# A change to a kernel

A Trainium2 kernel in raw Bass. Each change is traced through the code before it is run; then its result is given, and at the end why.

## The inputs

From the reference program:

~~~python
kernel_name = 'mk_decoder_postln_d1_seqx_r4_aee5e3'
~~~

The reference program's inputs, by name, type and shape:

~~~text
x: float32 [8, 256, 256]
ctx_1024: float32 [8, 256, 256]
L0_attn_A_log: float32 [256, 16]
L0_attn_W_B: float32 [16, 256]
L0_attn_W_C: float32 [256, 16]
L0_attn_D_skip: float32 [256]
L0_attn_log_dt: float32 [256]
L0_attn_W_in: float32 [512, 256]
L0_attn_b_in: float32 [512]
L0_attn_W_out: float32 [256, 256]
L0_attn_b_out: float32 [256]
L0_attn_ln_g: float32 [256]
L0_attn_ln_b: float32 [256]
L0_xattn_igate_w: float32 [8, 768]
L0_xattn_igate_b: float32 [8]
L0_xattn_fgate_w: float32 [8, 768]
L0_xattn_fgate_b: float32 [8]
L0_xattn_norm_w: float32 [256]
L0_ffn_gate_w: float32 [6, 256]
L0_ffn_gate_b: float32 [6]
L0_ffn_ew1: float32 [6, 256, 256]
L0_ffn_ew2: float32 [6, 256, 256]
L0_ffn_ew3: float32 [6, 256, 256]
L0_ffn_fc1: float32 [256, 256]
L0_ffn_fc2: float32 [256, 256]
L0_ffn_fc3: float32 [256, 256]
~~~

## The kernel

This version passes the check below. Parts that the changes do not touch are left out, as marked.

~~~python
import math
import concourse.bass as bass
from concourse import mybir
F32 = mybir.dt.float32
F32R = mybir.dt.float32r
BF16 = mybir.dt.bfloat16
I32 = mybir.dt.int32
ALU = mybir.AluOpType
ACT = mybir.ActivationFunctionType
X = mybir.AxisListType.X
P = 128
B, S, D = 8, 256, 256
T = B * S // P
KC = D // P
NG = 4
GT = T // NG
GN = GT * P
NS = 16
NH, DH = 8, 32
HG = P // DH
DV = DH + 1
NE = 6
EPS = 1e-5
LOG_FLOOR = -math.log(1e-8)
QK_SCALE = DH ** -0.5
MASKED = -1e30
C_LOGDT, C_DSKIP, C_BIN, C_LNG, C_LNB, C_ALOG, C_GB = 0, 2, 4, 8, 10, 12, 44
N_COLS = 46
def build(nc, x, ctx, ctx_t, cols, rows, win_t, wb_t, wc_t, wout_t, gates_t, moe_w, router_t, out):
    class Region:
        def __init__(self, start):
            self.at = start
        def __call__(self, name, shape, dt=F32):
            size = int(np_prod(shape[1:])) * (2 if dt == BF16 else 4)
            t = nc.alloc_sbuf_tensor_at(name, shape, dt, offset=self.at)
            self.at += (size + 31) // 32 * 32
            return t
    def np_prod(xs):
        n = 1
        for v in xs:
            n *= v
        return n
    keep = Region((nc.sbuf_base + 31) // 32 * 32)
    x_tm = keep("x_tm", [P, T, D])
    x1 = keep("x1", [P, T, D])
    xq_t = keep("xq_t", [P, KC, B * S])
    acc = keep("acc", [P, T, D])
# ... lines 48 to 51 left out
    ident = keep("ident", [P, P])
# ... lines 53 to 59 left out
    pow_e = keep("pow_e", [P, 16])
# ... lines 61 to 70 left out
    stats = keep("stats", [P, T, 6])
    mv = keep("mv", [P, T, 2])
    rstd = keep("rstd", [P, T])
# ... lines 74 to 142 left out
    fa = rr_("fa", [P, S])
# ... lines 144 to 149 left out
    mx = rr_("mx", [P, S])
    nmx = rr_("nmx", [P, S])
# ... lines 152 to 156 left out
    gm = rr_("gm", [P, 2, S], F32R)
# ... lines 158 to 187 left out
    ps = nc.alloc_psum_tensor("ps", [P, 8, 512], F32)
    apad = nc.dram_tensor("apad", [NS, 3 * P], F32).ap()
    gd = nc.dram_tensor("gd", [2, B, NH, S], F32).ap()
    md = nc.dram_tensor("md", [2, B, NH, NH, S], F32).ap()
    names = {}
    def sem(name):
        assert name not in names
        names[name] = nc.alloc_semaphore(name)
        return names[name]
    def wait(eng, s, n):
        if not isinstance(n, int) or n > 0:
            eng.wait_ge(s, n)
# ... lines 200 to 220 left out
    lns = [{k: sem(f"{k}_{i}") for k in ("stats", "aggr", "vareps", "rstd", "normed", "turned", "hi", "lo")}
           for i in range(2)]
# ... lines 223 to 229 left out
    s_gc, s_gs, s_gt, s_fa, s_fe, s_fl, s_em, s_e1, s_wx, s_gh, s_gl, s_tt, s_tok, s_gmd = (
        sem(n) for n in ("gates_copied", "gates_ordered", "gates_turned", "f_abs", "f_exp", "f_ln", "exp_neg_max",
                         "carry_weight", "key_weight", "gm_hi", "gm_lo", "rows_turned", "rows_copied", "gm_stored"))
    s_row_step = sem("row_step")
# ... lines 234 to 236 left out
     s_hw, s_r2) = (
# ... lines 238 to 250 left out
    U = 4 * (NE + 1)
    def tile_ps(bank, k):
        return ps[:, bank, k * P:(k + 1) * P]
    def gate_ps(t):
        return ps[:, 6, t * 2 * NH:(t + 1) * 2 * NH]
    block_cm = nc.Block()
    with block_cm as block:
        @block.sync
        def _(sp):
# ... lines 260 to 282 left out
            def load_k(i, b):
                for h in range(HG):
                    sp.dma_start(kbd[i][h * DH:(h + 1) * DH, :, h, :], cxv[:, :, h, bass.ds(b * S, S)])\
                        .then_inc(s_in[i], 16)
            def load_ctx_q(i, b):
                sp.dma_start(ctb[i][:], ctv[:, bass.ds(b * 2, 2), :]).then_inc(s_in[i], 16)
                sp.dma_start(qb[i][:], xq_t[:, :, bass.ds(b * S, S)]).then_inc(s_in[i], 16)
            def load_gates(i, b):
                sp.dma_start(decl[i][0:2 * NH, :].bitcast(F32),
                             bass.AP(gd.tensor, b * (NH * S), [[B * NH * S, 2], [S, NH], [1, S]])).then_inc(s_in[i], 16)
                sp.dma_start(decr[i][2 * NH:, :, :].rearrange("p h n -> p (h n)").bitcast(F32),
                             bass.AP(md.tensor, b * (NH * NH * S),
                                     [[B * NH * NH * S, 2], [NH * S, NH], [1, NH * S]])).then_inc(s_in[i], 16)
# ... lines 296 to 305 left out
                        .then_inc(s_oneh, 16)
            sp.wait_ge(s_yl, KC * NG)
            sp.wait_ge(s_o, 2 * NG)
            sp.wait_ge(s_q, KC * NG)
            for i in range(2):
                load_ctx_q(i, i)
            sp.wait_ge(s_gh, 2)
            sp.wait_ge(s_gl, 2)
            sp.dma_start(gd.rearrange("a b h n -> (a b h) n"), gm[:, 0, :].bitcast(F32)).then_inc(s_gmd, 16)
            sp.dma_start(bass.AP(md.tensor, 0, [[NH * NH * S, 2 * B], [NH * S + S, NH], [1, S]]),
                         gm[:, 1, :].bitcast(F32)).then_inc(s_gmd, 16)
            sp.wait_ge(s_gmd, 32)
            for i in range(2):
                load_gates(i, i)
            with sp.Fori(0, B // 2 - 1) as it:
                for i in range(2):
                    b = it * 2 + (i + 2)
                    sp.wait_ge(s_num, it * 8 + (i * 4 + 2))
                    load_k(i, b)
                    load_ctx_q(i, b)
# ... lines 326 to 330 left out
            for n in range(NG):
                sp.wait_ge(s_fout, GT * (n + 1))
                sp.dma_start(ov[:, n * GT:(n + 1) * GT, :], acc[:, n * GT:(n + 1) * GT, :]).then_inc(s_store, 16)
            sp.wait_ge(s_store, 16 * NG)
        @block.gpsimd
        def _(pool):
# ... lines 337 to 349 left out
            def rsqrt(eps_sem, n, lo, hi, src, done):
                pool.wait_ge(eps_sem, n)
                gp.tensor_tensor(src[:, lo:hi], src[:, lo:hi], pow_e[:, 0:hi - lo], ALU.pow).then_inc(done, 1)
# ... lines 353 to 392 left out
            def root_and_shift(n):
                rsqrt(s_ve1, n + 1, n * GT, (n + 1) * GT, rstd, s_rs1)
                pool.wait_ge(s_rs1, n + 1)
                gs = slice(n * GT, (n + 1) * GT)
                pool.wait_ge(s_neg, n + 1)
                gp.tensor_tensor(shift[:, gs], shift[:, gs], rstd[:, gs], ALU.mult).then_inc(s_shift, 1)
# ... lines 399 to 417 left out
            def values(b, i):
                pool.wait_ge(s_vm, b + 1)
                gp.tensor_tensor(vb[i][:, :, :, 0:DH],
                                 ctb[i][:, :, :].rearrange("p c (h d) -> p c h d", h=NH),
                                 vmean[:, :, :].unsqueeze(3).broadcast_to([P, 2, NH, DH]),
                                 ALU.subtract).then_inc(s_vb, 1)
                pool.wait_ge(s_vb, b + 1)
                wait(pool, s_st, b)
                gp.tensor_tensor(wv[:], vb[i][:, 0, :, :],
                                 tok[:, 3, bass.ds(b * NH, NH)].unsqueeze(2).broadcast_to([P, NH, DV]),
                                 ALU.mult).then_inc(s_wv, 1)
            def head_root(b):
                pool.wait_ge(s_var_step, b * 3 + 3)
                gp.tensor_tensor(rsd[:].rearrange("p a h -> p (a h)"), var[:].rearrange("p a h -> p (a h)"),
                                 pow_e[:, 0:2 * NH], ALU.pow).then_inc(s_rsd, 1)
            def residual(b):
                pool.wait_ge(s_hn, b + 1)
                hnv = hn[:].rearrange("p a h d -> p a (h d)")
                gp.tensor_tensor(hnv, hnv, norm_w_row.unsqueeze(1).broadcast_to([P, 2, D]), ALU.mult)\
                    .then_inc(s_hw, 1)
                pool.wait_ge(s_hw, b + 1)
                gp.tensor_tensor(x_tm[:, bass.ds(b * 2, 2), :], hnv, x1[:, bass.ds(b * 2, 2), :],
                                 ALU.add).then_inc(s_r2, 1)
            values(0, 0)
            values(1, 1)
            def pool_step(b, i, last=False):
                head_root(b - 1)
                if not last:
                    values(b + 1, 1 - i)
                residual(b - 1)
            with pool.Fori(0, B // 2 - 1) as it:
                pool_step(it * 2 + 1, 1)
                pool_step(it * 2 + 2, 0)
            pool_step(B - 1, 1, last=True)
            for n in range(2):
                rsqrt(lns[1]["vareps"], n + 1, n * GT, (n + 1) * GT, rstd, lns[1]["rstd"])
            head_root(B - 1)
            rsqrt(lns[1]["vareps"], 3, 2 * GT, 3 * GT, rstd, lns[1]["rstd"])
            residual(B - 1)
            rsqrt(lns[1]["vareps"], 4, 3 * GT, 4 * GT, rstd, lns[1]["rstd"])
            for u in range(U):
                e, n = divmod(u, 4)
                for f in range(KC):
                    pool.wait_ge(s_hh, KC * u + f + 1)
                    wait(pool, s_yr, 2 * (u - 1))
                    gp.tensor_tensor(hl[u % 2][:, f, :], hbuf[:, f, :], hh[u % 2][:, f, :].bitcast(F32),
                                     ALU.subtract).then_inc(s_hl, 1)
                if n == 1 and e < NE:
                    wait(pool, s_yr, 2 * 4 * e)
                    split_expert(pool, gp, nc, raw, wh, wl, s_raw, s_wh, s_wl, e + 1)
                if e == NE and n >= 1:
# ... lines 469 to 471 left out
        def _(act):
            sc = nc.scalar
            act.wait_ge(s_col, 16)
            sc.activation(dt[:], col[:, C_LOGDT:C_LOGDT + KC], ACT.Exp).then_inc(s_edt, 1)
            act.wait_ge(s_decay_step, 1)
            sc.activation(log_a[:], log_a[:], ACT.Exp).then_inc(s_ea, 1)
            act.wait_ge(s_decay_step, 4)
            sc.activation(half_pow[:, :, :, 1], log_a[:], ACT.Exp, scale=float(P)).then_inc(s_p128, 1)
            def powers(q):
                act.wait_ge(s_dmul, q + 1)
                v = decay_pow[:, 4 * q:4 * q + 4, :, :]
                sc.activation(v, v, ACT.Exp).then_inc(s_dexp, 1)
            def hi_parts(ln, n, first_bank, after=None):
                for c in range(KC):
                    act.wait_ge(ln["turned"], KC * n + c + 1)
                    sc.activation(xh[:, c, n * GN:(n + 1) * GN], ps[:, first_bank + c, :], ACT.Copy)\
                        .then_inc(ln["hi"], 1)
            def x_proj(n):
                for j in range(KC):
                    act.wait_ge(s_proj, KC * n + j + 1)
                    act.wait_ge(s_bin2, 1)
                    sc.activation(xq_t[:, j, n * GN:(n + 1) * GN], ps[:, 2 + j, :], ACT.Identity,
                                  bias=b_in2[:, j:j + 1]).then_inc(s_projc, 1)
            def gate_z(n, c):
                act.wait_ge(s_zp, KC * n + c + 1)
                sc.activation(z_t[:, c, n * GN:(n + 1) * GN], ps[:, 4 + c, :], ACT.Silu,
                              bias=b_in2[:, KC + c:KC + c + 1]).then_inc(s_zc, 1)
# ... lines 499 to 538 left out
            for n in range(NG + 2):
                if n < NG:
                    for c in range(KC):
                        act.wait_ge(s_y, KC * n + c + 1)
                        wait(act, s_o, 2 * (n - 1))
                        sc.activation(yh[n % 2][:, c, :], ybuf[n % 2][:, c, :], ACT.Copy).then_inc(s_yh, 1)
                if n >= 2:
                    act.wait_ge(s_shift, n - 1)
                    for t in range((n - 2) * GT, (n - 1) * GT):
                        sc.activation(x1[:, t, :], x_tm[:, t, :], ACT.Identity, bias=shift[:, t:t + 1],
                                      scale=rstd[:, t:t + 1]).then_inc(s_x1, 1)
                    for c in range(KC):
                        act.wait_ge(s_x1t, KC * (n - 2) + c + 1)
                        sc.activation(xq_t[:, c, (n - 2) * GN:(n - 1) * GN], ps[:, c, :], ACT.Copy).then_inc(s_q, 1)
            act.wait_ge(s_g, NG)
            sc.activation(small[:].rearrange("p t g -> p (t g)"), ps[:, 6, 0:T * 2 * NH], ACT.Copy)\
                .then_inc(s_gc, 1)
            act.wait_ge(s_gt, 1)
            sc.activation(fa[:], ps[:, 7, S:2 * S], ACT.Abs, bias=col[:, C_GB + 1:C_GB + 2]).then_inc(s_fa, 1)
            act.wait_ge(s_fa, 1)
            sc.activation(fe[:], fa[:], ACT.Exp, scale=-1.0).then_inc(s_fe, 1)
            act.wait_ge(s_fe, 1)
            sc.activation(fl[:], fe[:], ACT.Ln, bias=1.0).then_inc(s_fl, 1)
            act.wait_ge(s_row_step, 6)
            sc.activation(wx[:], g[:, 0:P], ACT.Exp, bias=nr127[:, 0:1]).then_inc(s_wx, 1)
            act.wait_ge(s_row_step, 5)
            sc.activation(e1[:], mx[:, P:S], ACT.Exp, scale=-1.0, bias=mx[:, P - 1:P]).then_inc(s_e1, 1)
            act.wait_ge(s_row_step, 8)
            sc.activation(em[:], mld[:], ACT.Exp, scale=-1.0).then_inc(s_em, 1)
            def act_step(b, i, first=False):
                def decay(gi):
                    g_ = b * 4 + gi
                    act.wait_ge(s_sc, g_ + 1)
                    wait(act, s_c, g_ - 1)
                    sc.activation(dec[:, gi % 2, :, :].rearrange("p h s -> p (h s)"), ps[:, gi % 2, :],
                                  ACT.Exp).then_inc(s_dec, 1)
                decay(0)
                decay(1)
                if not first:
                    square(b - 1, 1 - i)
                decay(2)
                decay(3)
                act.wait_ge(s_num, b * 4 + 2)
                sc.activation(nm[i][:, 0, :, :].rearrange("p h d -> p (h d)"), ps[:, 4, 0:NH * DV],
                              ACT.Copy).then_inc(s_n0, 1)
            def square(b, i):
                act.wait_ge(s_n0, b + 1)
                act.wait_ge(s_n1, b + 1)
                sc.activation(sq[:], nm[i][:, :, :, 0:DH], ACT.Square).then_inc(s_sq, 1)
            act_step(0, 0, first=True)
            with act.Fori(0, B // 2 - 1) as it:
                act_step(it * 2 + 1, 1)
                act_step(it * 2 + 2, 0)
            act_step(B - 1, 1)
            hi_parts(lns[1], 0, 6)
            square(B - 1, 1)
            def silu(u):
                for f in range(KC):
                    act.wait_ge(s_ab, KC * u + f + 1)
                    wait(act, s_h, KC * (u - 1) + f + 1)
                    sc.activation(sil[:, f, :], ps[:, 2 * f, :], ACT.Silu).then_inc(s_sil, 1)
                    act.wait_ge(s_h, KC * u + f + 1)
                    wait(act, s_yr, 2 * (u - 1))
                    sc.activation(hh[u % 2][:, f, :], hbuf[:, f, :], ACT.Copy).then_inc(s_hh, 1)
            hi_parts(lns[1], 1, 4)
            silu(0)
            hi_parts(lns[1], 2, 6)
            hi_parts(lns[1], 3, 6)
            for u in range(1, U):
                silu(u)
                if u == 3:
                    for n in range(NG):
                        act.wait_ge(s_lg, n + 1)
                        sc.activation(lgt[:, n * GN:(n + 1) * GN], ps[0:NE, 6 + n % 2, :], ACT.Copy)\
                            .then_inc(s_lgc, 1)
                elif u == 4:
                    act.wait_ge(s_gate, 1)
                    sc.activation(pe_[:], lg[:], ACT.Exp, scale=-1.0).then_inc(s_pexp, 1)
        @block.vector
        def _(dve):
            v = nc.vector
            def moments(n, src, sems, negate=False):
                st, ag, ve, rs_ = sems
                for t in range(n * GT, (n + 1) * GT):
                    v.bn_stats(stats[:, t, :], src[:, t, :]).then_inc(st, 1)
                for t in range(n * GT, (n + 1) * GT):
                    dve.wait_ge(st, t + 1)
                    v.bn_aggr(mv[:, t, :], stats[:, t, :]).then_inc(ag, 1)
                dve.wait_ge(ag, (n + 1) * GT)
                if negate:
                    v.tensor_scalar(shift[:, n * GT:(n + 1) * GT], mv[:, n * GT:(n + 1) * GT, 0], -1.0, None, ALU.mult)\
                        .then_inc(s_neg, 1)
                v.tensor_scalar(rstd[:, n * GT:(n + 1) * GT], mv[:, n * GT:(n + 1) * GT, 1], EPS, None,
                                ALU.add).then_inc(ve, 1)
            def normalise(n, src, sems, done_norm, dst):
                dve.wait_ge(sems[3], n + 1)
                for t in range(n * GT, (n + 1) * GT):
                    v.tensor_scalar(dst(t), src[:, t, :], mv[:, t, 0:1], rstd[:, t:t + 1],
                                    ALU.subtract, ALU.mult).then_inc(done_norm, 1)
            def stats_of(n, src, sems, done_norm, dst):
                moments(n, src, sems)
                normalise(n, src, sems, done_norm, dst)
# ... lines 641 to 656 left out
            def exponents(q):
                dims = [P, 4, KC, P]
                v.tensor_tensor(decay_pow[:, 4 * q:4 * q + 4, :, :],
                                tsteps[:].unsqueeze(1).unsqueeze(1).broadcast_to(dims),
                                log_a[:, :, 4 * q:4 * q + 4].rearrange("p c s -> p s c").unsqueeze(3)
                                .broadcast_to(dims), ALU.mult).then_inc(s_dmul, 1)
            def lo_parts(ln, n, first_bank):
                for c in range(KC):
                    dve.wait_ge(ln["hi"], KC * n + c + 1)
                    v.tensor_tensor(xl[:, c, n * GN:(n + 1) * GN], ps[:, first_bank + c, :],
                                    xh[:, c, n * GN:(n + 1) * GN].bitcast(F32), ALU.subtract)\
                        .then_inc(ln["lo"], 1)
            ln = lns[0]
            ln1_sems = (ln["stats"], ln["aggr"], ln["vareps"], ln["rstd"])
            def moments1(n):
                dve.wait_ge(s_x[n], 16)
                moments(n, x_tm, ln1_sems)
            def normalise1(n):
                normalise(n, x_tm, ln1_sems, ln["normed"], lambda t: x1[:, t, :])
# ... lines 676 to 720 left out
            for n in range(NG + 1):
# ... lines 722 to 733 left out
                if n >= 1:
                    m = n - 1
                    dve.wait_ge(s_x2b, m + 1)
                    for k in range(2):
                        dve.wait_ge(s_o, 2 * m + k + 1)
                        xt = x_tm[:, m * GT + 2 * k:m * GT + 2 * k + 2, :].rearrange("p t d -> p (t d)")
                        v.scalar_tensor_tensor(xt, xt, 2.0, ps[:, 2 + k, :], ALU.mult, ALU.add).then_inc(s_r, 1)
                    dve.wait_ge(s_r, 2 * n)
                    moments(m, x_tm, r1_sems, negate=True)
            dve.wait_ge(s_gc, 1)
            gv = small[:].rearrange("p (b c) (i h) -> p c i b h", c=2, i=2)
            for c in range(2):
                for dup in range(2):
                    v.tensor_copy(gsel[:, c, :, dup, :, :], gv[:, c, :, :, :]).then_inc(s_gs, 1)
            dve.wait_ge(s_gt, 1)
            dve.wait_ge(s_fa, 1)
            v.tensor_scalar(fm[:], ps[:, 7, S:2 * S], col[:, C_GB + 1:C_GB + 2], 0.0, ALU.add, ALU.min)\
                .then_inc(s_row_step, 1)
            dve.wait_ge(s_row_step, 1)
            dve.wait_ge(s_fl, 1)
            v.tensor_tensor(ls[:], fm[:], fl[:], ALU.subtract).then_inc(s_row_step, 1)
            dve.wait_ge(s_row_step, 2)
            v.tensor_tensor_scan(fcum[:], ones[:], ls[:], 0.0, ALU.mult, ALU.add).then_inc(s_row_step, 1)
            dve.wait_ge(s_row_step, 3)
            v.scalar_tensor_tensor(g[:], ps[:, 7, 0:S], col[:, C_GB:C_GB + 1], fcum[:], ALU.add, ALU.subtract)\
                .then_inc(s_row_step, 1)
            dve.wait_ge(s_row_step, 4)
            v.tensor_tensor_scan(mx[:], g[:], g[:], -3e38, ALU.max, ALU.max).then_inc(s_row_step, 1)
            dve.wait_ge(s_row_step, 5)
            v.tensor_scalar(nr127[:], mx[:, P - 1:P], -1.0, None, ALU.mult).then_inc(s_row_step, 1)
            v.tensor_scalar(nmx[:], mx[:], -1.0, None, ALU.mult).then_inc(s_row_step, 1)
            v.tensor_tensor(mld[:], fcum[:], mx[:], ALU.add).then_inc(s_row_step, 1)
            v.tensor_copy(gm[:, 0, :], g[:]).then_inc(s_gh, 1)
            dve.wait_ge(s_row_step, 7)
            v.tensor_copy(gm[:, 1, :], nmx[:]).then_inc(s_gh, 1)
            dve.wait_ge(s_gh, 2)
            H = B * NH
            v.tensor_tensor(gm[H:, 0, :], g[H:, :], gm[H:, 0, :].bitcast(F32), ALU.subtract).then_inc(s_gl, 1)
            v.tensor_tensor(gm[H:, 1, :], nmx[H:, :], gm[H:, 1, :].bitcast(F32), ALU.subtract).then_inc(s_gl, 1)
            dve.wait_ge(s_tt, 1)
            v.tensor_copy(tok[:, 0:3, :].rearrange("p k r -> p (k r)"), ps[:, 6, 0:3 * H]).then_inc(s_tok, 1)
            v.tensor_scalar(tok[:, 3, :], ps[:, 6, 3 * H:4 * H], QK_SCALE, None, ALU.mult).then_inc(s_tok, 1)
            def head_means(b, i):
                dve.wait_ge(s_in[i], (b + (2 - i)) * (B * 8) if not isinstance(b, int) else 128 * (b // 2 + 1))
                wait(dve, s_vm, b)
                v.tensor_reduce(vsum[:], ctb[i][:].rearrange("p c (h d) -> p c h d", h=NH), X, ALU.add)\
                    .then_inc(s_vs, 1)
                dve.wait_ge(s_vs, b + 1)
                wait(dve, s_vb, b)
                v.tensor_scalar(vmean[:], vsum[:], 1.0 / DH, None, ALU.mult).then_inc(s_vm, 1)
            def decayed(b, gi):
                g_ = b * 4 + gi
                dve.wait_ge(s_dec, g_ + 1)
                wait(dve, s_num, g_ - 3)
                v.scalar_tensor_tensor(cmat[:, gi, :, :].rearrange("p h s -> p (h s)"),
                                       ps[:, 2 + gi % 2, :], QK_SCALE,
                                       dec[:, gi % 2, :, :].rearrange("p h s -> p (h s)"),
                                       ALU.mult, ALU.mult).then_inc(s_c, 1)
            def mask_state(b):
                dve.wait_ge(s_st, b + 1)
                wait(dve, s_int, b)
                v.tensor_tensor(state[:].rearrange("p c h d -> p c (h d)"),
                                ps[:, 7, 0:2 * HG * DV].rearrange("p (c n) -> p c n", c=KC),
                                block_mask[:].rearrange("p h d -> p (h d)").unsqueeze(1)
                                .broadcast_to([P, KC, HG * DV]), ALU.mult).then_inc(s_sbd, 1)
            def carried(b):
                dve.wait_ge(s_int, b + 1)
                v.tensor_tensor(carry[:], ps[:, 6, 0:NH * DV].rearrange("p (h d) -> p h d", h=NH),
                                tok[:, 2, bass.ds(b * NH, NH)].unsqueeze(2).broadcast_to([P, NH, DV]),
                                ALU.mult).then_inc(s_car, 1)
            def normaliser(b, i):
                dve.wait_ge(s_car, b + 1)
                dve.wait_ge(s_num, b * 4 + 4)
                v.tensor_tensor(nm[i][:, 1, :, :].rearrange("p h d -> p (h d)"), ps[:, 5, 0:NH * DV],
                                carry[:].rearrange("p h d -> p (h d)"), ALU.add).then_inc(s_n1, 1)
                dve.wait_ge(s_n1, b + 1)
                dve.wait_ge(s_n0, b + 1)
                v.tensor_tensor(nrm[:], nm[i][:, :, :, DH], tok[:, 0:2, bass.ds(b * NH, NH)], ALU.max)\
                    .then_inc(s_norm_step, 1)
                dve.wait_ge(s_norm_step, b * 5 + 1)
                v.scalar_tensor_tensor(nrm[:], nm[i][:, :, :, DH], -1.0, nrm[:], ALU.mult, ALU.max)\
                    .then_inc(s_norm_step, 1)
                dve.wait_ge(s_norm_step, b * 5 + 2)
                v.tensor_scalar(nrm[:], nrm[:], 1e-6, None, ALU.add).then_inc(s_norm_step, 1)
                dve.wait_ge(s_norm_step, b * 5 + 3)
                v.reciprocal(rec[:], nrm[:]).then_inc(s_norm_step, 1)
                dve.wait_ge(s_norm_step, b * 5 + 4)
                v.tensor_tensor(rec2[:], rec[:], rec[:], ALU.mult).then_inc(s_norm_step, 1)
            def variance(b):
                dve.wait_ge(s_sq, b + 1)
                v.tensor_reduce(ssum[:], sq[:], X, ALU.add).then_inc(s_var_step, 1)
                dve.wait_ge(s_var_step, b * 3 + 1)
                dve.wait_ge(s_norm_step, b * 5 + 5)
                v.tensor_tensor(ssum[:], ssum[:], rec2[:], ALU.mult).then_inc(s_var_step, 1)
                dve.wait_ge(s_var_step, b * 3 + 2)
                v.tensor_scalar(var[:], ssum[:], 1.0 / DH, EPS, ALU.mult, ALU.add).then_inc(s_var_step, 1)
            def head_norm(b, i):
                dve.wait_ge(s_rsd, b + 1)
                v.tensor_tensor(rr[:], rsd[:], rec[:], ALU.mult).then_inc(s_rr, 1)
                dve.wait_ge(s_rr, b + 1)
                v.tensor_tensor(hn[:], nm[i][:, :, :, 0:DH], rr[:].unsqueeze(3).broadcast_to([P, 2, NH, DH]),
                                ALU.mult).then_inc(s_hn, 1)
            def dve_step(b, i, first=False, last=False):
                decayed(b, 0)
                decayed(b, 1)
                if not first:
                    normaliser(b - 1, 1 - i)
                mask_state(b)
                decayed(b, 2)
                if not first:
                    variance(b - 1)
                decayed(b, 3)
                carried(b)
                if not last and not first:
                    head_means(b + 1, 1 - i)
                if not first:
                    head_norm(b - 1, 1 - i)
            dve.wait_ge(s_tok, 2)
            head_means(0, 0)
            head_means(1, 1)
            dve_step(0, 0, first=True)
            with dve.Fori(0, B // 2 - 1) as it:
                dve_step(it * 2 + 1, 1)
                dve_step(it * 2 + 2, 0)
            dve_step(B - 1, 1, last=True)
            ln = lns[1]
            ln_sems = (ln["stats"], ln["aggr"], ln["vareps"], ln["rstd"])
            def moments2(n):
                dve.wait_ge(s_r2, 2 * (n + 1))
                moments(n, x_tm, ln_sems)
            def normalise2(n):
                normalise(n, x_tm, ln_sems, ln["normed"], lambda t: acc[:, t, :])
            def hidden(u):
                for f in range(KC):
                    dve.wait_ge(s_sil, KC * u + f + 1)
                    wait(dve, s_hl, KC * (u - 1) + f + 1)
                    v.tensor_tensor(hbuf[:, f, :], sil[:, f, :], ps[:, 2 * f + 1, :], ALU.mult).then_inc(s_h, 1)
            def accumulate(u):
                e, n = divmod(u, 4)
                for k in range(GT):
                    t = n * GT + k
                    dve.wait_ge(s_yr, 2 * u + k // 2 + 1)
                    y = ps[:, 4 + k // 2, (k % 2) * D:(k % 2 + 1) * D]
                    if e == 0:
                        v.tensor_tensor(acc[:, t, :], y, acc[:, t, :], ALU.add).then_inc(s_acc, 1)
                    else:
                        dve.wait_ge(s_acc, GT * (u - 4) + k + 1)
                        v.scalar_tensor_tensor(acc[:, t, :], y, ge[:, t, e - 1:e], acc[:, t, :],
                                               ALU.mult, ALU.add).then_inc(s_acc, 1)
                if e == NE:
                    dve.wait_ge(s_acc, GT * (u + 1))
                    stats_of(n, acc, (s_fst, s_fag, s_fve, s_frs), s_fout, lambda t: acc[:, t, :])
            bc = [P, T, NE]
            step = [0]
            def then(ins):
                step[0] += 1
                ins.then_inc(s_gate, 1)
                dve.wait_ge(s_gate, step[0])
            def add_gate_bias():
                dve.wait_ge(s_lg, NG + 1)
                then(v.tensor_tensor(lg[:], ps[:, 7, 0:T * NE].rearrange("p (t e) -> p t e", t=T),
                                     gate_b_row.unsqueeze(1).broadcast_to(bc), ALU.add))
# ... lines 896 to 899 left out
                def pick(p, m, onehot_out):
                    then(v.tensor_reduce(m[:], p[:], X, ALU.max))
                    then(v.tensor_tensor(eq[:], p[:], m[:].unsqueeze(2).broadcast_to(bc), ALU.is_equal))
                    then(v.tensor_tensor(kk[:], eq[:], prio[:].unsqueeze(1).broadcast_to(bc), ALU.mult))
                    then(v.tensor_reduce(km[:], kk[:], X, ALU.max))
                    then(v.tensor_tensor(onehot_out[:], kk[:], km[:].unsqueeze(2).broadcast_to(bc), ALU.is_equal))
# ... lines 906 to 908 left out
                then(v.tensor_tensor(oh1[:], oh1[:], oh2[:], ALU.add))
                then(v.tensor_tensor(oh1[:], oh1[:], pr[:], ALU.mult))
                then(v.tensor_tensor(m1[:], m1[:], m2[:], ALU.add))
                then(v.tensor_scalar(m1[:], m1[:], 1e-8, None, ALU.add))
                then(v.reciprocal(rw[:], m1[:]))
                then(v.tensor_tensor(ge[:], oh1[:], rw[:].unsqueeze(2).broadcast_to(bc), ALU.mult))
            moments2(0)
            moments2(1)
            normalise2(0)
            normalise2(1)
            lo_parts(ln, 0, 6)
            normaliser(B - 1, 1)
            lo_parts(ln, 1, 4)
            variance(B - 1)
            moments2(2)
            head_norm(B - 1, 1)
            normalise2(2)
            hidden(0)
            moments2(3)
            lo_parts(ln, 2, 6)
            normalise2(3)
            hidden(1)
            accumulate(0)
            lo_parts(ln, 3, 6)
            for u in range(2, U):
                hidden(u)
                if u == 4:
                    add_gate_bias()
                elif u == 5:
                    gating()
                accumulate(u - 1)
            accumulate(U - 1)
        @block.tensor
        def _(pe):
            te = nc.tensor
            def three(out_, wh_, wl_, rh_, rl_, first, last):
                te.matmul(out_, wh_, rh_, start=first, stop=False)
                te.matmul(out_, wl_, rh_, start=False, stop=False)
                return te.matmul(out_, wh_, rl_, start=False, stop=last)
# ... lines 948 to 958 left out
            def turn(lnx, n, src, first_bank, banks_read):
                pe.wait_ge(lnx["normed"], GT * (n + 1))
                wait(pe, lnx["lo"], banks_read)
                for c in range(KC):
                    for k in range(GT):
                        last_ = te.transpose(tile_ps(first_bank + c, k), src[:, n * GT + k, c * P:(c + 1) * P],
                                             ident[:])
                    last_.then_inc(lnx["turned"], 1)
            def project(n, j, c):
                sl = slice(n * GN, (n + 1) * GN)
                return three(ps[:, 2 + j, :], wih[:, c, j * P:(j + 1) * P], wil[:, c, j * P:(j + 1) * P],
                             xh[:, c, sl], xl[:, c, sl], c == 0, c == KC - 1)
            def project_x(n, j):
                pe.wait_ge(lns[0]["lo"], KC * (n + 1))
                pe.wait_ge(s_wil, 1)
                wait(pe, s_projc, KC * (n - 1) + j + 1)
                for c in range(KC):
                    last_ = project(n, j, c)
                last_.then_inc(s_proj, 1)
            def project_z(n, j, c):
                pe.wait_ge(lns[0]["lo"], KC * NG)
                wait(pe, s_zc, KC * (n - 1) + j + 1)
                last_ = project(n, KC + j, c)
                if c == KC - 1:
                    last_.then_inc(s_zp, 1)
# ... lines 984 to 993 left out
            def decay_sums(first, last):
                for s in range(first, last):
                    pe.wait_ge(s_dexp, s // 4 + 1)
                    for c in range(KC):
                        last_ = te.matmul(ps[:, 7, s:s + 2 * NS:NS], decay_pow[:, s, c, :], half_pow[:, c, s, :],
                                          start=c == 0, stop=c == KC - 1)
                return last_
            def context_gates(t):
                pe.wait_ge(s_gwc, 1)
                pe.wait_ge(s_cxt, 16)
                for c in range(KC):
                    te.matmul(gate_ps(t), cx_t[:, c, t * P:(t + 1) * P], gw_ctx[:, c, :],
                              start=t == 0 and c == 0, stop=False)
# ... lines 1007 to 1066 left out
            def mix(n):
                pe.wait_ge(s_xmtc, n + 1)
                pe.wait_ge(s_wc3, 2)
                pe.wait_ge(s_zc, KC * NG)
                for c in range(KC):
                    wait(pe, s_u, KC * (n - 1) + c + 1)
                    te.matmul(ps[:, 4 + c, :], wc3[:, c * P:(c + 1) * P], xm_t[:, n * GN:(n + 1) * GN],
                              start=True, stop=True).then_inc(s_wcd, 1)
# ... lines 1075 to 1085 left out
            def turn_x1(n):
                pe.wait_ge(s_x1, GT * (n + 1))
                wait(pe, s_q, KC * n)
                for c in range(KC):
                    for k in range(GT):
                        last_ = te.transpose(tile_ps(c, k), x1[:, n * GT + k, c * P:(c + 1) * P], ident[:])
                    last_.then_inc(s_x1t, 1)
            def gates(n):
                pe.wait_ge(s_q, KC * (n + 1))
                for t in range(n * GT, (n + 1) * GT):
                    for c in range(KC):
                        last_ = te.matmul(gate_ps(t), xq_t[:, c, t * P:(t + 1) * P], gw[:, c, :],
                                          start=False, stop=t == T - 1 and c == KC - 1)
                last_.then_inc(s_g, 1)
# ... lines 1100 to 1117 left out
            H = B * NH
# ... lines 1119 to 1141 left out
            def numerator(b, i, gi):
                c, hg = divmod(gi, 2)
                pe.wait_ge(s_c, b * 4 + (gi + 1))
                pe.wait_ge(s_vb, b + 1)
                wait(pe, s_n1 if c else s_n0, b)
                for h in range(HG):
                    hd = hg * HG + h
                    last_ = te.matmul(ps[:, 4 + c, hd * DV:(hd + 1) * DV], cmat[:, gi, h, :],
                                      vb[i][:, c, hd, :], start=True, stop=True)
                last_.then_inc(s_num, 1)
            def state_sum(b, i):
                pe.wait_ge(s_wv, b + 1)
                wait(pe, s_sbd, b)
                for hg in range(2):
                    last_ = te.matmul(ps[:, 7, hg * HG * DV:(hg + 1) * HG * DV], ctb[i][:, 0, hg * P:(hg + 1) * P],
                                      wv[:, hg * HG:(hg + 1) * HG, :].rearrange("p h d -> p (h d)"),
                                      start=True, stop=True)
                last_.then_inc(s_st, 1)
            def carry_sum(b, i):
                pe.wait_ge(s_sbd, b + 1)
                wait(pe, s_car, b)
                for hg in range(2):
                    last_ = te.matmul(ps[:, 6, hg * HG * DV:(hg + 1) * HG * DV], qb[i][:, hg, P:S],
                                      state[:, hg, :, :].rearrange("p h d -> p (h d)"), start=True, stop=True)
                last_.then_inc(s_int, 1)
            def pe_step(b, i, first=False):
                pe.wait_ge(s_in[i], (b + (2 - i)) * (B * 8) if not isinstance(b, int) else 128 * (b // 2 + 1))
                scores(b, i, 0)
                if not first:
                    numerator(b - 1, 1 - i, 2)
                scores(b, i, 1)
                if not first:
                    numerator(b - 1, 1 - i, 3)
                state_sum(b, i)
                scores(b, i, 2)
                numerator(b, i, 0)
                scores(b, i, 3)
                carry_sum(b, i)
                numerator(b, i, 1)
            pe_step(0, 0, first=True)
            with pe.Fori(0, B // 2 - 1) as it:
                pe_step(it * 2 + 1, 1)
                pe_step(it * 2 + 2, 0)
            pe_step(B - 1, 1)
            numerator(B - 1, 1, 2)
            numerator(B - 1, 1, 3)
            pe.wait_ge(s_car, B)
            pe.wait_ge(s_sbd, B)
            def up(u):
                e, n = divmod(u, 4)
                pe.wait_ge(s_wl, 3 * (e + 1))
                sl = slice(n * GN, (n + 1) * GN)
                for f in range(KC):
                    wait(pe, s_h, KC * (u - 1) + f + 1)
                    for m in range(2):
                        for c in range(KC):
                            fs = slice(f * P, (f + 1) * P)
                            last_ = three(ps[:, 2 * f + m, :], wh[e % 2][:, m, c, fs], wl[e % 2][:, m, c, fs],
                                          xh[:, c, sl], xl[:, c, sl], c == 0, c == KC - 1)
                    last_.then_inc(s_ab, 1)
            def down(u):
                e, n = divmod(u, 4)
                pe.wait_ge(s_hl, KC * (u + 1))
                for k in range(GT):
                    wait(pe, s_acc, GT * (u - 1) + 2 * (k // 2) + 2)
                    for f in range(KC):
                        last_ = three(ps[:, 4 + k // 2, (k % 2) * D:(k % 2 + 1) * D],
                                      hh[u % 2][:, f, k * P:(k + 1) * P], hl[u % 2][:, f, k * P:(k + 1) * P],
                                      wh[e % 2][:, 2, f, :], wl[e % 2][:, 2, f, :], f == 0, f == KC - 1)
                    if k % 2:
                        last_.then_inc(s_yr, 1)
            def logits(n):
                pe.wait_ge(s_wr2, 2)
                wait(pe, s_lgc, n - 1)
                for c in range(KC):
                    sl = slice(n * GN, (n + 1) * GN)
                    last_ = three(ps[0:NE, 6 + n % 2, :], wrh[:, c, :], wrl[:, c, :], xh[:, c, sl], xl[:, c, sl],
                                  c == 0, c == KC - 1)
                last_.then_inc(s_lg, 1)
            turn(lns[1], 0, acc, 6, 0)
            pe.wait_ge(s_n0, B)
            pe.wait_ge(s_n1, B)
            turn(lns[1], 1, acc, 4, 0)
            pe.wait_ge(lns[1]["lo"], KC)
            up(0)
            turn(lns[1], 2, acc, 6, KC)
            pe.wait_ge(lns[1]["lo"], KC * 2)
            up(1)
            down(0)
            turn(lns[1], 3, acc, 6, KC * 3)
            for u in range(2, U):
                if u <= 3:
                    pe.wait_ge(lns[1]["lo"], KC * (u + 1))
                up(u)
                if u == 3:
                    logits(0)
                    logits(1)
                elif u == 4:
                    pe.wait_ge(s_lgc, NG)
                    for t in range(T):
                        last = te.transpose(ps[:, 7, t * NE:(t + 1) * NE], lgt[:, t * P:(t + 1) * P],
                                            ident[0:NE, 0:NE])
                    last.then_inc(s_lg, 1)
                down(u - 1)
                if u == 3:
# ... lines 1247 to 1249 left out
def split_expert(pool, gp, nc, raw, wh, wl, s_raw, s_wh, s_wl, e):
    pool.wait_ge(s_raw, 16 * (e + 1))
    for m in range(3):
        gp.tensor_copy(wh[e % 2][:, m], raw[:, m]).then_inc(s_wh, 1)
        pool.wait_ge(s_wh, 3 * e + m + 1)
        gp.tensor_tensor(wl[e % 2][:, m], raw[:, m], wh[e % 2][:, m].bitcast(F32), ALU.subtract).then_inc(s_wl, 1)
def kernel(**inputs):
# ... lines 1257 to 1261 left out
    def by_part(v):
        return v.reshape(-1, P).T
    def per_row(v):
        return np.tile(v, 2 * B).reshape(P, 1)
# ... lines 1266 to 1286 left out
    args = [nc.dram_tensor(k, v.shape, mb.dt.from_np(v.dtype), kind="ExternalInput").ap() for k, v in arrays.items()]
    o = nc.dram_tensor("out_x", (B * S, D), mb.dt.float32, kind="ExternalOutput").ap()
# ... lines 1289 to 1292 left out
~~~

## The check

Each version is built for the chip and then run in the instruction-level simulator with its race detector on. The run must end, and the outputs must be finite and agree with the reference within bounds. A version can fail by a data race, a semaphore race, a deadlock, NaN or inf, wrong values, a read of memory that it has not written, or a refusal by the build. The simulator fills memory that was never written with NaN and refuses most reads of bytes that still belong to an earlier tile. The race detector takes semaphore waits and drains, with what follows from them, as order. Queue order serves between TensorE's matmuls and transposes, except in the row-tile case below; on another engine it does not order a compute instruction's write after an earlier compute instruction's read, whatever the distance. It also counts as data races, when nothing orders them, two engines on one PSUM bank and 32-partition quadrant, reads included; two matmuls from different row tiles of one tiling mode into one bank and quadrant; and two Pool instructions in which different Q7 cores both read or both write the same 16 partitions, the cores being counted from each operand's start partition. A wait on an engine's compute instruction covers its earlier compute instructions. Most reads of SBUF or PSUM bytes last written under another tensor's name are refused, padding included.

## Change 1, to the kernel above

~~~diff
--- before.py
+++ after.py
@@ -309,9 +309,9 @@
             sp.wait_ge(s_q, KC * NG)
             for i in range(2):
                 load_ctx_q(i, i)
-            sp.wait_ge(s_gh, 2)
+            sp.wait_ge(s_gl, 1)
+            sp.dma_start(gd.rearrange("a b h n -> (a b h) n"), gm[:, 0, :].bitcast(F32)).then_inc(s_gmd, 16)
             sp.wait_ge(s_gl, 2)
-            sp.dma_start(gd.rearrange("a b h n -> (a b h) n"), gm[:, 0, :].bitcast(F32)).then_inc(s_gmd, 16)
             sp.dma_start(bass.AP(md.tensor, 0, [[NH * NH * S, 2 * B], [NH * S + S, NH], [1, S]]),
                          gm[:, 1, :].bitcast(F32)).then_inc(s_gmd, 16)
             sp.wait_ge(s_gmd, 32)
@@ -438,23 +438,29 @@
                 pool.wait_ge(s_hw, b + 1)
                 gp.tensor_tensor(x_tm[:, bass.ds(b * 2, 2), :], hnv, x1[:, bass.ds(b * 2, 2), :],
                                  ALU.add).then_inc(s_r2, 1)
+            def norm2_root(b, i):
+                pool.wait_ge(lns[1]["vareps"], b + 1)
+                gp.tensor_tensor(rstd[:, 2 * i:2 * i + 2], rstd[:, 2 * i:2 * i + 2], pow_e[:, 0:2], ALU.pow)\
+                    .then_inc(lns[1]["rstd"], 1)
             values(0, 0)
             values(1, 1)
-            def pool_step(b, i, last=False):
+            def pool_step(b, i, norm2=True, last=False):
+                if norm2:
+                    norm2_root(b - 2, i)
                 head_root(b - 1)
                 if not last:
                     values(b + 1, 1 - i)
                 residual(b - 1)
-            with pool.Fori(0, B // 2 - 1) as it:
-                pool_step(it * 2 + 1, 1)
+            pool_step(1, 1, norm2=False)
+            with pool.Fori(0, B // 2 - 2) as it:
                 pool_step(it * 2 + 2, 0)
+                pool_step(it * 2 + 3, 1)
+            pool_step(B - 2, 0)
             pool_step(B - 1, 1, last=True)
-            for n in range(2):
-                rsqrt(lns[1]["vareps"], n + 1, n * GT, (n + 1) * GT, rstd, lns[1]["rstd"])
             head_root(B - 1)
-            rsqrt(lns[1]["vareps"], 3, 2 * GT, 3 * GT, rstd, lns[1]["rstd"])
+            norm2_root(B - 2, 0)
             residual(B - 1)
-            rsqrt(lns[1]["vareps"], 4, 3 * GT, 4 * GT, rstd, lns[1]["rstd"])
+            norm2_root(B - 1, 1)
             for u in range(U):
                 e, n = divmod(u, 4)
                 for f in range(KC):
@@ -550,16 +556,17 @@
                     for c in range(KC):
                         act.wait_ge(s_x1t, KC * (n - 2) + c + 1)
                         sc.activation(xq_t[:, c, (n - 2) * GN:(n - 1) * GN], ps[:, c, :], ACT.Copy).then_inc(s_q, 1)
+            sc.activation(fa[0:1, 0:1], ident[0:1, 0:1], ACT.Exp).then_inc(s_fa, 1)
             act.wait_ge(s_g, NG)
             sc.activation(small[:].rearrange("p t g -> p (t g)"), ps[:, 6, 0:T * 2 * NH], ACT.Copy)\
                 .then_inc(s_gc, 1)
             act.wait_ge(s_gt, 1)
             sc.activation(fa[:], ps[:, 7, S:2 * S], ACT.Abs, bias=col[:, C_GB + 1:C_GB + 2]).then_inc(s_fa, 1)
-            act.wait_ge(s_fa, 1)
+            act.wait_ge(s_fa, 2)
             sc.activation(fe[:], fa[:], ACT.Exp, scale=-1.0).then_inc(s_fe, 1)
             act.wait_ge(s_fe, 1)
             sc.activation(fl[:], fe[:], ACT.Ln, bias=1.0).then_inc(s_fl, 1)
-            act.wait_ge(s_row_step, 6)
+            act.wait_ge(s_row_step, 7)
             sc.activation(wx[:], g[:, 0:P], ACT.Exp, bias=nr127[:, 0:1]).then_inc(s_wx, 1)
             act.wait_ge(s_row_step, 5)
             sc.activation(e1[:], mx[:, P:S], ACT.Exp, scale=-1.0, bias=mx[:, P - 1:P]).then_inc(s_e1, 1)
@@ -586,11 +593,12 @@
                 act.wait_ge(s_n1, b + 1)
                 sc.activation(sq[:], nm[i][:, :, :, 0:DH], ACT.Square).then_inc(s_sq, 1)
             act_step(0, 0, first=True)
+            act_step(1, 1)
             with act.Fori(0, B // 2 - 1) as it:
-                act_step(it * 2 + 1, 1)
                 act_step(it * 2 + 2, 0)
-            act_step(B - 1, 1)
+                act_step(it * 2 + 3, 1)
             hi_parts(lns[1], 0, 6)
+            hi_parts(lns[1], 1, 2)
             square(B - 1, 1)
             def silu(u):
                 for f in range(KC):
@@ -600,7 +608,6 @@
                     act.wait_ge(s_h, KC * u + f + 1)
                     wait(act, s_yr, 2 * (u - 1))
                     sc.activation(hh[u % 2][:, f, :], hbuf[:, f, :], ACT.Copy).then_inc(s_hh, 1)
-            hi_parts(lns[1], 1, 4)
             silu(0)
             hi_parts(lns[1], 2, 6)
             hi_parts(lns[1], 3, 6)
@@ -746,7 +753,7 @@
                 for dup in range(2):
                     v.tensor_copy(gsel[:, c, :, dup, :, :], gv[:, c, :, :, :]).then_inc(s_gs, 1)
             dve.wait_ge(s_gt, 1)
-            dve.wait_ge(s_fa, 1)
+            dve.wait_ge(s_fa, 2)
             v.tensor_scalar(fm[:], ps[:, 7, S:2 * S], col[:, C_GB + 1:C_GB + 2], 0.0, ALU.add, ALU.min)\
                 .then_inc(s_row_step, 1)
             dve.wait_ge(s_row_step, 1)
@@ -759,17 +766,18 @@
                 .then_inc(s_row_step, 1)
             dve.wait_ge(s_row_step, 4)
             v.tensor_tensor_scan(mx[:], g[:], g[:], -3e38, ALU.max, ALU.max).then_inc(s_row_step, 1)
+            H = B * NH
+            v.tensor_copy(gm[:, 0, :], g[:]).then_inc(s_gh, 1)
             dve.wait_ge(s_row_step, 5)
+            v.tensor_scalar(nmx[:], mx[:], -1.0, None, ALU.mult).then_inc(s_row_step, 1)
+            dve.wait_ge(s_gh, 1)
+            v.tensor_tensor(gm[H:, 0, :], g[H:, :], gm[H:, 0, :].bitcast(F32), ALU.subtract).then_inc(s_gl, 1)
+            dve.wait_ge(s_row_step, 6)
+            v.tensor_copy(gm[:, 1, :], nmx[:]).then_inc(s_gh, 1)
             v.tensor_scalar(nr127[:], mx[:, P - 1:P], -1.0, None, ALU.mult).then_inc(s_row_step, 1)
-            v.tensor_scalar(nmx[:], mx[:], -1.0, None, ALU.mult).then_inc(s_row_step, 1)
+            dve.wait_ge(s_gh, 2)
+            v.tensor_tensor(gm[H:, 1, :], nmx[H:, :], gm[H:, 1, :].bitcast(F32), ALU.subtract).then_inc(s_gl, 1)
             v.tensor_tensor(mld[:], fcum[:], mx[:], ALU.add).then_inc(s_row_step, 1)
-            v.tensor_copy(gm[:, 0, :], g[:]).then_inc(s_gh, 1)
-            dve.wait_ge(s_row_step, 7)
-            v.tensor_copy(gm[:, 1, :], nmx[:]).then_inc(s_gh, 1)
-            dve.wait_ge(s_gh, 2)
-            H = B * NH
-            v.tensor_tensor(gm[H:, 0, :], g[H:, :], gm[H:, 0, :].bitcast(F32), ALU.subtract).then_inc(s_gl, 1)
-            v.tensor_tensor(gm[H:, 1, :], nmx[H:, :], gm[H:, 1, :].bitcast(F32), ALU.subtract).then_inc(s_gl, 1)
             dve.wait_ge(s_tt, 1)
             v.tensor_copy(tok[:, 0:3, :].rearrange("p k r -> p (k r)"), ps[:, 6, 0:3 * H]).then_inc(s_tok, 1)
             v.tensor_scalar(tok[:, 3, :], ps[:, 6, 3 * H:4 * H], QK_SCALE, None, ALU.mult).then_inc(s_tok, 1)
@@ -833,15 +841,42 @@
                 dve.wait_ge(s_rr, b + 1)
                 v.tensor_tensor(hn[:], nm[i][:, :, :, 0:DH], rr[:].unsqueeze(3).broadcast_to([P, 2, NH, DH]),
                                 ALU.mult).then_inc(s_hn, 1)
-            def dve_step(b, i, first=False, last=False):
+            ln = lns[1]
+            def stats2(b, i):
+                for k in range(2):
+                    v.bn_stats(stats[:, 2 * i + k, :], x_tm[:, bass.ds(b * 2 + k, 1), :]
+                               .rearrange("p t d -> p (t d)")).then_inc(ln["stats"], 1)
+            def moments2(b, i):
+                for k in range(2):
+                    v.bn_aggr(mv[:, 2 * i + k, :], stats[:, 2 * i + k, :]).then_inc(ln["aggr"], 1)
+                dve.wait_ge(ln["aggr"], b * 2 + 2)
+                v.tensor_scalar(rstd[:, 2 * i:2 * i + 2], mv[:, 2 * i:2 * i + 2, 1], EPS, None, ALU.add)\
+                    .then_inc(ln["vareps"], 1)
+            def normalise2(b, i):
+                dve.wait_ge(ln["rstd"], b + 1)
+                for k in range(2):
+                    v.tensor_scalar(acc[:, bass.ds(b * 2 + k, 1), :].rearrange("p t d -> p (t d)"),
+                                    x_tm[:, bass.ds(b * 2 + k, 1), :].rearrange("p t d -> p (t d)"),
+                                    mv[:, 2 * i + k, 0:1], rstd[:, 2 * i + k:2 * i + k + 1],
+                                    ALU.subtract, ALU.mult).then_inc(ln["normed"], 1)
+            def dve_step(b, i, first=False, norm2=True, last=False):
                 decayed(b, 0)
                 decayed(b, 1)
                 if not first:
                     normaliser(b - 1, 1 - i)
+                if norm2:
+                    dve.wait_ge(s_r2, b - 1)
                 mask_state(b)
+                if norm2:
+                    stats2(b - 2, i)
+                    dve.wait_ge(ln["stats"], b * 2 - 2)
                 decayed(b, 2)
+                if norm2:
+                    moments2(b - 2, i)
                 if not first:
                     variance(b - 1)
+                if norm2:
+                    normalise2(b - 2, i)
                 decayed(b, 3)
                 carried(b)
                 if not last and not first:
@@ -851,18 +886,13 @@
             dve.wait_ge(s_tok, 2)
             head_means(0, 0)
             head_means(1, 1)
-            dve_step(0, 0, first=True)
-            with dve.Fori(0, B // 2 - 1) as it:
-                dve_step(it * 2 + 1, 1)
+            dve_step(0, 0, first=True, norm2=False)
+            dve_step(1, 1, norm2=False)
+            with dve.Fori(0, B // 2 - 2) as it:
                 dve_step(it * 2 + 2, 0)
+                dve_step(it * 2 + 3, 1)
+            dve_step(B - 2, 0)
             dve_step(B - 1, 1, last=True)
-            ln = lns[1]
-            ln_sems = (ln["stats"], ln["aggr"], ln["vareps"], ln["rstd"])
-            def moments2(n):
-                dve.wait_ge(s_r2, 2 * (n + 1))
-                moments(n, x_tm, ln_sems)
-            def normalise2(n):
-                normalise(n, x_tm, ln_sems, ln["normed"], lambda t: acc[:, t, :])
             def hidden(u):
                 for f in range(KC):
                     dve.wait_ge(s_sil, KC * u + f + 1)
@@ -912,25 +942,29 @@
                 then(v.tensor_scalar(m1[:], m1[:], 1e-8, None, ALU.add))
                 then(v.reciprocal(rw[:], m1[:]))
                 then(v.tensor_tensor(ge[:], oh1[:], rw[:].unsqueeze(2).broadcast_to(bc), ALU.mult))
-            moments2(0)
-            moments2(1)
-            normalise2(0)
-            normalise2(1)
             lo_parts(ln, 0, 6)
+            lo_parts(ln, 1, 2)
             normaliser(B - 1, 1)
-            lo_parts(ln, 1, 4)
             variance(B - 1)
-            moments2(2)
+            dve.wait_ge(s_r2, B - 1)
+            stats2(B - 2, 0)
+            dve.wait_ge(ln["stats"], T - 2)
+            moments2(B - 2, 0)
             head_norm(B - 1, 1)
-            normalise2(2)
+            normalise2(B - 2, 0)
             hidden(0)
-            moments2(3)
+            dve.wait_ge(s_r2, B)
+            stats2(B - 1, 1)
+            dve.wait_ge(ln["stats"], T)
+            moments2(B - 1, 1)
             lo_parts(ln, 2, 6)
-            normalise2(3)
             hidden(1)
+            normalise2(B - 1, 1)
             accumulate(0)
+            hidden(2)
             lo_parts(ln, 3, 6)
-            for u in range(2, U):
+            accumulate(1)
+            for u in range(3, U):
                 hidden(u)
                 if u == 4:
                     add_gate_bias()
@@ -1179,19 +1213,17 @@
                 carry_sum(b, i)
                 numerator(b, i, 1)
             pe_step(0, 0, first=True)
+            pe_step(1, 1)
             with pe.Fori(0, B // 2 - 1) as it:
-                pe_step(it * 2 + 1, 1)
                 pe_step(it * 2 + 2, 0)
-            pe_step(B - 1, 1)
-            numerator(B - 1, 1, 2)
-            numerator(B - 1, 1, 3)
-            pe.wait_ge(s_car, B)
-            pe.wait_ge(s_sbd, B)
-            def up(u):
+                pe_step(it * 2 + 3, 1)
+            def up(u, second_banks_read=0):
                 e, n = divmod(u, 4)
                 pe.wait_ge(s_wl, 3 * (e + 1))
                 sl = slice(n * GN, (n + 1) * GN)
                 for f in range(KC):
+                    if f == 1:
+                        wait(pe, lns[1]["lo"], second_banks_read)
                     wait(pe, s_h, KC * (u - 1) + f + 1)
                     for m in range(2):
                         for c in range(KC):
@@ -1218,21 +1250,27 @@
                     last_ = three(ps[0:NE, 6 + n % 2, :], wrh[:, c, :], wrl[:, c, :], xh[:, c, sl], xl[:, c, sl],
                                   c == 0, c == KC - 1)
                 last_.then_inc(s_lg, 1)
+            numerator(B - 1, 1, 2)
+            pe.wait_ge(s_car, B)
+            pe.wait_ge(s_sbd, B)
             turn(lns[1], 0, acc, 6, 0)
+            numerator(B - 1, 1, 3)
+            pe.wait_ge(s_c, 4 * B)
+            turn(lns[1], 1, acc, 2, 0)
+            pe.wait_ge(s_dec, 4 * B)
+            pe.wait_ge(lns[1]["lo"], KC)
+            up(0, KC * 2)
+            turn(lns[1], 2, acc, 6, KC)
+            up(1)
             pe.wait_ge(s_n0, B)
             pe.wait_ge(s_n1, B)
-            turn(lns[1], 1, acc, 4, 0)
-            pe.wait_ge(lns[1]["lo"], KC)
-            up(0)
-            turn(lns[1], 2, acc, 6, KC)
-            pe.wait_ge(lns[1]["lo"], KC * 2)
-            up(1)
             down(0)
-            turn(lns[1], 3, acc, 6, KC * 3)
             for u in range(2, U):
                 if u <= 3:
                     pe.wait_ge(lns[1]["lo"], KC * (u + 1))
                 up(u)
+                if u == 2:
+                    turn(lns[1], 3, acc, 6, KC * 3)
                 if u == 3:
                     logits(0)
                     logits(1)
~~~

### Trace

1. The hunks in the diff's order.
   - SP: the `gd` store moves ahead, gated by `s_gl` 1. The `md` store is gated by `s_gl` 2.
   - Pool: `norm2_root` works on two columns of `rstd` per step. The loop is peeled to b = 1, 2..5, 6, 7, and the four `rsqrt` calls go.
   - ACT: a one-element Exp from `ident` into `fa` raises `s_fa`. The waits become `s_fa` 2 and `s_row_step` 7.
   - ACT: the loop is re-peeled. `hi_parts` n=1 moves to banks 2 and 3, before `square(B - 1, 1)`.
   - DVE: the wait becomes `s_fa` 2. `gm`, `nmx`, `nr127` and `mld` are reordered.
   - DVE: `stats2`, `moments2` and `normalise2` go into `dve_step`, using slots 2i+k of `stats`, `mv` and `rstd`. They read `x_tm` and write `acc`.
   - DVE tail: a new order, with `hidden(1)`, `accumulate(0)`, `hidden(2)`, `lo_parts(ln, 3, 6)`, `accumulate(1)`.
   - PE: the loop is re-peeled and `up` gains `second_banks_read`. Turn 1 goes to banks 2 and 3, and turn 3 moves inside the u loop, after `up(2)`.

2. SP store. Does `s_gl` 1 cover both halves of `gm[:, 0, :]`? DVE issues the copy (`s_gh` 1), waits `s_gh` 1, then subtracts on rows H and up (`s_gl` 1). The copy is therefore complete before the subtraction, and `s_gl` 1 covers all 128 rows. The later `gm[:, 1, :]` writes are disjoint. `dve.wait_ge(s_gh, 1)` closes it.

3. Row steps now count fm 1, ls 2, fcum 3, g 4, mx 5, nmx 6, nr127 7, mld 8. The copy of `nmx` waits 6. ACT reads `nr127` behind 7, `mx` behind 5 and `mld` behind 8. `gm[:, 0, :]` copies `g` behind 4. The printed readers agree with the new numbers.

4. The Exp into `fa`. `ident` was already read by the x1 transposes whose `s_x1t` ACT has waited on, so it is written. Can the Abs write of `fa` meet the Exp write? ACT waits `s_gt` 1 before Abs. DVE has by then waited `s_gc`, a later ACT instruction than the Exp, and the order selection it feeds precedes the turned gates. Both readers of `fa`'s count wait for 2. What `rr_` overlays is in lines left out and is not used here.

5. Loop waits. For b = it*2+3, i = 1, `s_in` asks (2it+4)*64 = 256 at it 0, and the integer form gives 128*(3//2+1) = 256. For b = it*2+2, i = 0, it asks 256, also equal. The head_means call for b+1 = 4 asks 6*64 = 384 = 128*3. These agree.

6. The pipelined norm at b = 2: DVE waits `s_r2` 1, which is residual(0) in pool_step(1). `stats` waits 2*2-2 = 2, `aggr` waits 2, `vareps` becomes 1, Pool's `norm2_root(0, 0)` waits 1, and `rstd` becomes 1. At b = 5 the values are `s_r2` 4, `stats` 8, `vareps` 4. At b = 7 they are `s_r2` 6, `stats` 12, `vareps` 6. Does Pool come round? pool_step(b-1) needs `s_vm` b+1 and `s_hn` b-1. Both are produced inside dve_step(b-1), so there is no cycle.

7. Slot reuse two steps later: `mv` and `rstd` columns 2i, 2i+1 are read by normalise2(b-4) and rewritten by moments2(b-2). Off TensorE, queue order does not serve for a compute instruction's write after an earlier compute instruction's read. DVE waits on its own later instructions in between, such as `dve.wait_ge(s_rr, b + 1)` in head_norm, which covers the earlier reads. `stats` is covered by the `aggr` wait. ACT's old reads of `rstd` precede `s_gc`. Closed.

8. PSUM in the tail. Turn 0 uses banks 6 and 7 behind `s_car` 8 and `s_sbd` 8. Turn 1 uses banks 2 and 3 behind `s_c` 32, the last read of the score banks. `up(0)` f=0 writes banks 0 and 1 behind `s_dec` 32. f=1 writes banks 2 and 3 behind `lo` 4, which also covers ACT's hi reads. `down(0)` writes banks 4 and 5 behind `s_n0` and `s_n1` 8. No conflict appears.

9. Does the tail advance up to `hidden(0)`? Turn 0 needs `normed` 4 and turn 1 needs 8; both exist from the loop. ACT does hi 0 and hi 1, and DVE does lo 0, lo 1, then normaliser(7), whose `s_num` 32 comes from numerator 3 issued before turn 1. ACT then squares, variance(7) follows, and Pool runs head_root(7), norm2_root(6), residual(7). PE passes `up(0)`, ACT runs silu(0), and DVE runs hidden(0), giving `s_h` 2. PE does turn 2 (`normed` 12, `lo` 2), giving `turned` 6, and `up(1)` with `s_h` 1 and 2. This part runs.

10. Where does ACT stand after silu(0)? Its unchanged lines are `hi_parts(lns[1], 2, 6)`, `hi_parts(lns[1], 3, 6)`, then `for u in range(1, U): silu(u)`. Hi 2 waits `turned` 5 and 6, which turn 2 supplies. Hi 3 waits `ln["turned"]` at KC*3+0+1 = 7.

11. Who raises `turned` to 7? Only `turn(lns[1], 3, acc, 6, KC*3)`, now under `if u == 2:` after `up(u)`. PE reaches u = 2 after `down(0)`, waits `lo` 6 (DVE's lo 2, which it gets), and enters up(2). There, f = 0 executes `wait(pe, s_h, KC * (u - 1) + f + 1)`, that is `s_h` >= 3.

12. Who raises `s_h` to 3? hidden(0) gave 1 and 2, and the third comes from hidden(1), f = 0. It executes `dve.wait_ge(s_sil, KC * u + f + 1)`, that is `s_sil` >= 3. silu(0) gave 2, and the third comes from silu(1), which stands behind hi_parts 3 in ACT's program.

13. The ring, checked for an escape: ACT waits `turned` 7, PE waits `s_h` 3, DVE waits `s_sil` 3. Each engine runs its own stream in program order, and the Trainium skill's overview says engines meet only through semaphores, so nothing can skip a wait. Could another increment fill in? `turned` of `lns[1]` comes only from `turn`, with KC per call: 2+2+2 = 6. `s_h` is raised only in `hidden`, and `s_sil` only in `silu`. No escape exists. The old order issued turn 3 before `up(2)`, so ACT could pass hi 3 there.

14. Other places. Turn 3 also waits `normed` 16, from `normalise2(B - 1, 1)`, which stands after hidden(1) on DVE. Even reaching it would therefore need silu(1), and the same ring closes through DVE a second way. DVE's lo 3 after hidden(2) fits a schedule where ACT's hi 3 comes after silu(2), but ACT's lines were not moved.

15. Weighing. The printed synchronisation before the tail holds in steps 2 to 8, with the overlays of `fa` and `acc` unseen. The stop in steps 10 to 13 is certain on every schedule and comes before any output store, since `s_fout` is never reached. The forecast is a deadlock: ACT at hi_parts 3, PE in up(2), DVE in hidden(1), with Pool then starved on `s_hh`.

Verdict before the run: it deadlocks (chance of passing: 2 in 100).

### Result

The version deadlocked.

~~~text
DeadlockException: Deadlock detected!
simulate(): machine quiescent with 50 timeline(s) still parked — deadlock:
  core 0 I-1149: parked on SemWait { wait: SyncWait { sync_type: semaphore, id: 162, ant_name: Some("turned_1"), wait_mode: sem_ge_imm, wait_value: Some(7), wait_reg: None }, receive_overhead_ns: 8 }
  core 0 I-2310: parked on SemWait { wait: SyncWait { sync_type: semaphore, id: 237, ant_name: Some("silu_done"), wait_mode: sem_ge_imm, wait_value: Some(3), wait_reg: None }, receive_overhead_ns: 11 }
  core 0 I-343: parked on SemWait { wait: SyncWait { sync_type: semaphore, id: 234, ant_name: Some("expert_lo"), wait_mode: sem_ge_imm, wait_value: Some(6), wait_reg: None }, receive_overhead_ns: 0 }
  core 0 I-4037: parked on SemWait { wait: SyncWait { sync_type: semaphore, id: 238, ant_name: Some("hidden_done"), wait_mode: sem_ge_imm, wait_value: Some(3), wait_reg: None }, receive_overhead_ns: 29 }
[cut]
~~~

## Trying a fix

Steps 10 to 13 found this: ACT parks on `turned_1` 7, PE on `hidden_done` 3, DVE on `silu_done` 3. `expert_lo` 6 is likely SP's raw reload. ACT's third `hi_parts` must follow `silu(2)`, matching DVE's `hidden(2)` and `lo_parts(ln, 3, 6)`, and keeping PE's moved turn.

~~~diff
--- before.py
+++ after.py
@@ -611,8 +611,9 @@
             silu(0)
             hi_parts(lns[1], 2, 6)
-            hi_parts(lns[1], 3, 6)
             for u in range(1, U):
                 silu(u)
-                if u == 3:
+                if u == 2:
+                    hi_parts(lns[1], 3, 6)
+                elif u == 3:
                     for n in range(NG):
                         act.wait_ge(s_lg, n + 1)
~~~

`silu(1)` now feeds `hidden(1)`, so `s_h` reaches 4 and `normed` 16; `up(2)`, turn 3, `silu(2)` and `hidden(2)` can proceed. Then ACT's hi 3 raises `hi` to 8, DVE's lo 3 raises `lo` to 8, and `up(3)` starts. No semaphore total changes. The remaining risk is a race that the deadlock hid, chiefly left-out overlays of `fa`, `acc` or the `xh` columns written earlier; the printed orders look closed. Chance of passing: 80 in 100.

The patched version passed the check.

The pass confirms that moving `hi_parts(lns[1], 3, 6)`, the fourth of ACT's parts since n counts from 0, behind `silu(2)` cures the deadlock, and that no race or wrong value was hidden behind it in the simulator; the patched version was not run on a chip. It adds no wait and keeps every hunk of the change. It gives up only ACT's place for that part ahead of `silu(1)` and `silu(2)`. The try's "must follow `silu(2)`" is stricter than the code: turn 3 needs `up(2)` and `normed` 16, which need `silu(1)` but nothing of `silu(2)`, so a place between the two would also break both rings (not run). The place after `silu(2)` matches DVE's order. That `expert_lo` 6 is SP's reload was a guess at left-out lines.

## Why change 1 failed

Each stream meets its waits in program order, so a step that one engine issues later must not be awaited ahead of the output which that engine needs first. This follows from the code. The Trainium skill's page on debugging hangs lists unsatisfiable semaphore waits as a cause, so a chip would hang too (not run). Before the change, turn 3 preceded `up(2)` and `normalise2(3)` preceded `hidden(1)`, which protected ACT's early part.

The trace in hindsight. Steps 10 to 13 decided it. Step 14 adds the `normed` 16 ring, which is also real; the patched version has neither ring. Step 4 leans partly on the gate turning in left-out lines, and the overlays of `fa` and `acc` stayed unseen. The deadlock does not settle those, but the pass of the patched version, which keeps these lines, closes them for the simulator.

To carry over. When a producer step is moved later on one engine of a pipelined tail, recount each wait on the consuming engines up to that step, and check that no consumer now waits for the moved step ahead of an output that the moved step itself needs, directly or through the steps before it.
